# A change to a kernel

A Trainium2 kernel in raw Bass. Each change is traced through the code before it is run; then its result is given, and at the end why.

## The inputs

From the reference program:

~~~python
kernel_name = 'mk_xattn_seq_d2_seqx_r4_4c130d'
~~~

The reference program's inputs, by name, type and shape:

~~~text
x: float32 [4, 512, 512]
ctx_2048: float32 [4, 512, 512]
L0_xattn_ln1_w: float32 [512]
L0_xattn_ln1_b: float32 [512]
L0_xattn_ln2_w: float32 [512]
L0_xattn_ln2_b: float32 [512]
L0_xattn_maa_x: float32 [512]
L0_xattn_maa_w1: float32 [512, 160]
L0_xattn_maa_w2: float32 [5, 32, 512]
L0_xattn_maa_stack: float32 [5, 512]
L0_xattn_time_decay: float32 [512]
L0_xattn_decay_w1: float32 [512, 64]
L0_xattn_decay_w2: float32 [64, 512]
L0_xattn_faaaa: float32 [32, 16]
L0_xattn_Wr: float32 [512, 512]
L0_xattn_Wk: float32 [512, 512]
L0_xattn_Wv: float32 [512, 512]
L0_xattn_Wg: float32 [512, 512]
L0_xattn_Wo: float32 [512, 512]
L0_xattn_gn_w: float32 [512]
L0_xattn_gn_b: float32 [512]
L0_xattn_ffn_maa_k: float32 [512]
L0_xattn_ffn_maa_r: float32 [512]
L0_xattn_ffn_Wk: float32 [512, 512]
L0_xattn_ffn_Wr: float32 [512, 512]
L0_xattn_ffn_Wv: float32 [512, 512]
L1_xattn_ln1_w: float32 [512]
L1_xattn_ln1_b: float32 [512]
L1_xattn_ln2_w: float32 [512]
L1_xattn_ln2_b: float32 [512]
L1_xattn_maa_x: float32 [512]
L1_xattn_maa_w: float32 [512]
L1_xattn_maa_k: float32 [512]
L1_xattn_maa_v: float32 [512]
L1_xattn_maa_r: float32 [512]
L1_xattn_maa_g: float32 [512]
L1_xattn_maa_w1: float32 [512, 160]
L1_xattn_maa_w2: float32 [5, 32, 512]
L1_xattn_time_decay: float32 [512]
L1_xattn_decay_w1: float32 [512, 64]
L1_xattn_decay_w2: float32 [64, 512]
L1_xattn_faaaa: float32 [32, 16, 1]
L1_xattn_Wr: float32 [512, 512]
L1_xattn_Wk: float32 [512, 512]
L1_xattn_Wv: float32 [512, 512]
L1_xattn_Wg: float32 [512, 512]
L1_xattn_Wo: float32 [512, 512]
L1_xattn_gn_w: float32 [512]
L1_xattn_gn_b: float32 [512]
L1_xattn_fmaa_k: float32 [512]
L1_xattn_fmaa_r: float32 [512]
L1_xattn_fWk: float32 [512, 512]
L1_xattn_fWr: float32 [512, 512]
L1_xattn_fWv: float32 [512, 512]
~~~

## The kernel

This version passes the check below. Parts that the changes do not touch are left out, as marked.

~~~python
import numpy as np
import concourse.bass as bass
from concourse import mybir
from contextlib import ExitStack
F32 = mybir.dt.float32
ALU = mybir.AluOpType
ACT = mybir.ActivationFunctionType
P = 128
LAYERS, B, T, C = 2, 4, 512, 512
H, S = 32, 16
CT, TT = C // P, T // P
DM, DD, NF = 32, 64, 5
EPS = 1e-5
VG = 4
GROUPS = S // VG
SLOTS = 3
NGROUP = CT * GROUPS
BW, BK, BR, BV, BG = range(NF)
LN1W, LN1B, MAAX, MAAW, MAAK, MAAR, MAAV, MAAG, TDECAY, UBONUS = range(10)
NVA = 10
MAA = {BW: MAAW, BK: MAAK, BR: MAAR, BV: MAAV, BG: MAAG}
GNW, GNB, LN2W, LN2B, FMK, FMR = range(6)
NVF = 6
WK, WR, WV, WG = range(4)
WO, FK, FR, FV = range(4)
# ... lines 26 to 51 stand in the diff
    def wait(self, engine, it, n):
        engine.wait_ge(self.sem, it * self.per + (n + self.primed))
def build(nc, x, weights_a, weights_f, maa_w1, maa_w2, decay_w1, decay_w2, vectors_a, vectors_f, prev, s0, consts, out):
    ctx = ExitStack()
    with ctx:
        def sb(name, shape):
            return ctx.enter_context(nc.sbuf_tensor(name, shape, F32))
        def flag(name, per=1, primed=0):
            return Flag(ctx.enter_context(nc.semaphore(name)), per, primed)
        wa = sb("wa", [P, 4, CT, C])
        wf = sb("wf", [P, 4, CT, C])
        mw1 = sb("mw1", [P, CT, NF * DM])
        mw2 = sb("mw2", [P, 2, C])
        dw1 = sb("dw1", [P, CT, DD])
        dw2 = sb("dw2", [DD, C])
        va = sb("va", [P, NVA, CT])
        vf = sb("vf", [P, NVF, CT])
        bonus = sb("bonus", [P, CT, P])
        cst = sb("cst", [P, NCONST, P])
        pv = sb("pv", [P, B, 2, CT])
        st0 = sb("st0", [P, B, CT, S])
        xres = sb("xres", [P, TT, C])
        xa = sb("xa", [P, CT, T + 1])
        sx = sb("sx", [P, CT, T])
        mixed = sb("mixed", [P, 4, CT, T])
        hid = sb("hid", [P, T])
        hid4 = sb("hid4", [DM, T])
        dhid = sb("dhid", [DD, T])
        kt = sb("kt", [P, 2, T])
        rt = sb("rt", [P, 2, T])
        vt = sb("vt", [P, 2, T])
        wt = sb("wt", [P, 2, T])
        ring = sb("ring", [P, SLOTS, VG, T])
        states = sb("states", [P, VG, T])
        rk = sb("rk", [P, T])
        uv = sb("uv", [P, T])
        sq = sb("sq", [P, T])
        yn = sb("yn", [P, T])
        stats = sb("stats", [P, TT, 6])
        mv = sb("mv", [P, TT, 2])
        vareps = sb("vareps", [P, TT])
        power = sb("power", [P, TT])
        rstd = sb("rstd", [P, TT])
        eps = sb("eps", [P, 1])
# ... lines 96 to 102 stand in the diff
        sig = mixed[:, 3]
        xk2, xr2, kk, rr = (mixed[:, i] for i in range(4))
        scratch = [rk, uv]
        work = [ctx.enter_context(nc.psum_tensor(f"work{i}", [P, 512], F32)) for i in range(WORK)]
# ... lines 107 to 116 stand in the diff
        bonus_ready = flag("bonus_ready")
        home = flag("home", 16)
        xn_in = flag("xn_in", 16)
        xres_in = flag("xres_in", 16)
        stats_done = flag("stats_done", 2 * TT)
        moments_done = flag("moments_done", 2 * TT)
        vareps_ready = flag("vareps_ready", 2)
        rstd_done = flag("rstd_done", 2)
        normed_ready = flag("normed_ready", 2 * TT)
# ... lines 126 to 132 stand in the diff
        mterm_done = flag("mterm_done", NF * CT)
        mix_ready = flag("mix_ready", NF * CT)
        exp_done = flag("exp_done", CT)
        w_ready = flag("w_ready", CT)
        k_ready = flag("k_ready", CT)
        r_ready = flag("r_ready", CT)
        v_ready = flag("v_ready", CT)
        rk_ready = flag("rk_ready", CT)
        bonus_sum = flag("bonus_sum", CT)
        uv_ready = flag("uv_ready", CT)
        uses = [len(range(s, NGROUP, SLOTS)) for s in range(SLOTS)]
        vb_in = [flag(f"vb_in{s}", uses[s] * VG * 16) for s in range(SLOTS)]
        kv_done = flag("kv_done", NGROUP * 2)
        scan_done = flag("scan_done", NGROUP * VG)
        rs_ready = flag("rs_ready", NGROUP * 3)
        reduced = flag("reduced", NGROUP)
        sq_ready = flag("sq_ready", CT)
        var_ready = flag("var_ready", CT)
        yln_done = flag("yln_done", CT)
        ystd_done = flag("ystd_done", CT)
        yn_ready = flag("yn_ready", CT)
        affine_done = flag("affine_done", CT)
# ... lines 155 to 161 stand in the diff
        xr2_ready = flag("xr2_ready", CT)
# ... lines 163 to 172 stand in the diff
            LEFT["v", c] = v_ready, c + 1
            LEFT["g", c] = gate_ready, c + 1
            LEFT["xc", c] = xc_ready, c + 1
            LEFT["fk", c] = relu_done, c + 1
        for t in range(TT):
            LEFT["wo", t] = xatt_ready, t + 1
            LEFT["fr", t] = rr_ready, t + 1
            LEFT["fv", t] = gated_done, t + 1
        for i in range(2):
            LEFT["maa_hidden", i] = hid_ready, i + 1
        for i, (f, c) in enumerate(MIX_ORDER):
            LEFT["mix", f, c] = mterm_done, i + 1
# ... lines 185 to 191 stand in the diff
            engine.sem_inc(gates_passed.sem, 1)
        def take(engine, it, job):
            full[BANK[job]].wait(engine, it, TURN[job] + 1)
        def spread(c, v):
            rows = vt[:, c % 2]
            step = rows.ap[0][0]
            return bass.AP(rows.tensor, rows.offset + v * step, [[S * step, P // S], [0, S], [1, T]])
        block = ctx.enter_context(nc.Block())
        @block.sync
# ... lines 201 to 212 stand in the diff
                sp.dma_start(vf[:], vectors_f[bass.ds(layer, 1)][0]).then_inc(weights_f_in.sem, 16)
                for i in range(4):
                    sp.dma_start(wf[:, i], weights_f[bass.ds(layer, 1)][0, :, i]).then_inc(weights_f_in.sem, 16)
                with sp.Fori(0, B) as b:
                    it = layer * B + b
                    for j in range(NGROUP):
                        c, q = j // GROUPS, j % GROUPS
                        if q == 0:
                            v_ready.wait(sp, it, c + 1)
                            pass_gate(sp)
                        if j >= SLOTS:
# ... lines 224 to 235 stand in the diff
                take(act, it, job)
                nc.scalar.activation(dst, bank(job)[0:dst.shape[0], :], func, **kw).then_inc(done.sem, 1)
            def leave_w(it, c):
                leave(it, ("w", c), wt[:, c % 2], ACT.Exp, exp_done, bias=va[:, TDECAY, c:c + 1])
                exp_done.wait(act, it, c + 1)
                nc.scalar.activation(wt[:, c % 2], wt[:, c % 2], ACT.Exp, scale=-1.0).then_inc(w_ready.sem, 1)
            def leave_tile(it, name, c, dst, done):
                leave(it, (name, c), dst[:, c % 2], ACT.Identity, done)
            def square(it, c):
                reduced.wait(act, it, GROUPS * (c + 1))
                if c > 0:
                    var_ready.wait(act, it, c)
                nc.scalar.activation(sq[:], py[c % 2][:], ACT.Square).then_inc(sq_ready.sem, 1)
            def deviation(it, c):
                var_ready.wait(act, it, c + 1)
                if c > 0:
                    yz_done.wait(act, it, c)
                nc.scalar.activation(yn[:], pvar[:], ACT.Ln, bias=eps[:, 0:1]).then_inc(yln_done.sem, 1)
                yln_done.wait(act, it, c + 1)
                nc.scalar.activation(yn[:], yn[:], ACT.Exp, scale=-0.5).then_inc(ystd_done.sem, 1)
            def affine(it, c):
# ... lines 257 to 281 stand in the diff
                        if c < CT - 1:
# ... lines 283 to 317 stand in the diff
            act.wait_ge(xn_in.sem, 16 * (1 + LAYERS * B))
        @block.gpsimd
        def _(pool):
# ... lines 321 to 334 stand in the diff
                        xatt_ready.wait(dve, it, t + 1)
                    nc.vector.bn_stats(stats[:, t], src[:, t]).then_inc(stats_done.sem, 1)
                stats_done.wait(dve, it, n + TT)
                pass_gate(dve)
                for t in range(TT):
                    nc.vector.bn_aggr(mv[:, t], stats[:, t]).then_inc(moments_done.sem, 1)
                moments_done.wait(dve, it, n + TT)
# ... lines 342 to 349 stand in the diff
                nc.vector.tensor_tensor(mixed[:, SLOT[f], c], scratch[i % 2][:], xa[:, c, 1:],
                                        ALU.add).then_inc(mix_ready.sem, 1)
            def ynorm(it, c):
                ystd_done.wait(dve, it, c + 1)
                nc.vector.tensor_tensor(yn[:], py[c % 2][:], yn[:], ALU.mult).then_inc(yn_ready.sem, 1)
            def ygate(it, c):
# ... lines 356 to 361 stand in the diff
                vb_in[s].wait(dve, it, (j // SLOTS + 1) * VG * 16)
                for i in range(2):
                    part = ring[:, s, 2 * i:2 * i + 2]
                    nc.vector.tensor_tensor(part, part, kt[:, h:h + 1].broadcast_to([P, 2, T]),
                                            ALU.mult).then_inc(kv_done.sem, 1)
                if q == 0:
                    w_ready.wait(dve, it, c + 1)
                if j > 0:
                    rs_ready.wait(dve, it, 3 * j)
                for i in range(VG):
                    kv_done.wait(dve, it, 2 * j + i // 2 + 1)
                    nc.vector.tensor_tensor_scan(states[:, i], wt[:, h], ring[:, s, i],
                                                 srow[:, c, VG * q + i:VG * q + i + 1],
                                                 ALU.mult, ALU.add).then_inc(scan_done.sem, 1)
                for i in range(2):
                    scan_done.wait(dve, it, VG * j + 2 * i + 2)
                    nc.vector.tensor_tensor(ring[:, s, 2 * i:2 * i + 2, 1:], states[:, 2 * i:2 * i + 2, 0:T - 1],
                                            rt[:, h:h + 1, 1:].broadcast_to([P, 2, T - 1]),
# ... lines 380 to 402 stand in the diff
                            mix_ready.wait(dve, it, i - 1)
                        if (f, c) == (BG, 0):
                            take(dve, it, ("decay_hidden",))
                        nc.vector.scalar_tensor_tensor(scratch[i % 2][:], bank(("mix", f, c))[:], va[:, MAA[f], c:c + 1],
                                                       sx[:, c], ALU.add, ALU.mult).then_inc(mterm_done.sem, 1)
                        if i > 0:
                            mix_add(it, i - 1)
                    mix_add(it, NF * CT - 1)
                    s0_ready.wait(dve, it, 1)
                    for c in range(CT):
                        k_ready.wait(dve, it, c + 1)
                        r_ready.wait(dve, it, c + 1)
                        v_ready.wait(dve, it, c + 1)
                        if c == 0:
                            mix_ready.wait(dve, it, NF * CT)
                        nc.vector.tensor_tensor(rk[:], rt[:, c % 2], kt[:, c % 2], ALU.mult).then_inc(rk_ready.sem, 1)
                        group(it, GROUPS * c)
                        bonus_sum.wait(dve, it, c + 1)
                        if c > 0:
# ... lines 422 to 455 stand in the diff
                        if t >= 2:
                            batch_done.wait(dve, it, t - 1)
                        nc.vector.tensor_tensor(scratch[t % 2][:], bank(("fv", t))[:], rr[:, t], ALU.mult).then_inc(gated_done.sem, 1)
                        gated_done.wait(dve, it, t + 1)
                        nc.vector.tensor_tensor(xres[:, t], xres[:, t], scratch[t % 2][:], ALU.add).then_inc(batch_done.sem, 1)
        @block.tensor
        def _(pe):
            pe.wait_ge(consts_in.sem, 3 * 16)
            def enter(it, job):
# ... lines 465 to 492 stand in the diff
                    enter(it, job)
                    lo = DM * f if f < 4 else 0
                    src = hid if f < 4 else hid4
                    filled(nc.tensor.matmul(bank(job)[:], mw2[lo:lo + DM, f // 4, P * c:P * (c + 1)], src[lo:lo + DM, :],
                                            start=True, stop=True), job)
            def project_w(it, c):
                dhid_ready.wait(pe, it, 1)
                enter(it, ("w", c))
                filled(nc.tensor.matmul(bank(("w", c))[:], dw2[:, P * c:P * (c + 1)], dhid[:], start=True, stop=True), ("w", c))
            def project_tile(it, name, which, f, c):
                mix_ready.wait(pe, it, (MIX_ORDER.index((f, CT - 1)) + 1))
                project(it, (name, c), wa[:, which], mixed[:, SLOT[f]], P * c)
            def reduce(it, j):
                c, q = j // GROUPS, j % GROUPS
                if q == 0 and c >= 2:
                    yn_ready.wait(pe, it, c - 1)
                rs_ready.wait(pe, it, 3 * (j + 1))
                for i in range(VG):
                    ins = nc.tensor.matmul(py[c % 2][:], cst[:, REDUCE + VG * q + i], ring[:, j % SLOTS, i],
                                           start=q == 0 and i == 0, stop=q == GROUPS - 1 and i == VG - 1)
                ins.then_inc(reduced.sem, 1)
            def variance(it, c):
                sq_ready.wait(pe, it, c + 1)
# ... lines 516 to 579 stand in the diff
def program(nc):
    shapes = {
        "x": [B, T, C], "weights_a": [LAYERS, P, 4, CT, C], "weights_f": [LAYERS, P, 4, CT, C],
        "maa_w1": [LAYERS, P, CT, NF * DM], "maa_w2": [LAYERS, P, 2, C], "decay_w1": [LAYERS, P, CT, DD],
        "decay_w2": [LAYERS, DD, C], "vectors_a": [LAYERS, P, NVA, CT], "vectors_f": [LAYERS, P, NVF, CT],
        "prev": [P, B, 2, CT], "s0": [P, B, CT, S], "consts": [P, NCONST, P],
    }
    args = {n: nc.dram_tensor(f"in_{n}", s, F32, kind="ExternalInput").ap() for n, s in shapes.items()}
    out = nc.dram_tensor("out", [B, T, C], F32, kind="ExternalOutput").ap()
    build(nc, *args.values(), out)
def constants():
    row = np.arange(P)
    same = (row[:, None] // S == row[None, :] // S).astype(np.float32)
    m = np.zeros((P, NCONST, P), np.float32)
    m[:, IDENT] = np.eye(P)
    m[:, HMEAN] = same / S
    m[:, CENTRE] = np.eye(P) - same / S
    m[:, HONES] = same
    for v in range(S):
        m[:, REDUCE + v] = same * ((row % S == v)[None, :] - 1.0 / S)
    return m
def kernel(**inputs):
    import concourse.bacc as bacc
    from concourse.bass_utils import run_bass_kernel_spmd
    a = {k: np.asarray(v) for k, v in inputs.items()}
    def both(names0, names1, lay):
        return np.ascontiguousarray(np.stack([lay([a["L0_xattn_" + n] if isinstance(n, str) else n for n in names0]),
                                              lay([a["L1_xattn_" + n] if isinstance(n, str) else n for n in names1])]))
    def rows(w):
        return w.reshape(CT, P, -1).transpose(1, 0, 2)
    def transposed(ws):
        return np.stack([rows(w.T) for w in ws], axis=1)
    def columns(vs):
        return np.stack([v.reshape(CT, P).T for v in vs], axis=1)
    order0, order1 = [1, 0, 3, 2, 4], [0, 1, 3, 2, 4]
    stack = a["L0_xattn_maa_stack"]
    def maa_in(names, order):
        w = a[names].reshape(C, NF, DM)[:, order].reshape(C, NF * DM)
        return rows(w)
    def maa_out(names, order):
        w = a[names][order]
        return np.stack([w[:4].reshape(4 * DM, C), np.concatenate([w[4]] * 4)], axis=1)
    ctx = a["ctx_2048"]
    feeds = {
        "x": a["x"],
        "weights_a": both(["Wk", "Wr", "Wv", "Wg"], ["Wk", "Wr", "Wv", "Wg"], transposed),
        "weights_f": both(["Wo", "ffn_Wk", "ffn_Wr", "ffn_Wv"], ["Wo", "fWk", "fWr", "fWv"], transposed),
        "maa_w1": np.stack([maa_in("L0_xattn_maa_w1", order0), maa_in("L1_xattn_maa_w1", order1)]),
        "maa_w2": np.stack([maa_out("L0_xattn_maa_w2", order0), maa_out("L1_xattn_maa_w2", order1)]),
        "decay_w1": both(["decay_w1"], ["decay_w1"], lambda w: rows(w[0])),
        "decay_w2": both(["decay_w2"], ["decay_w2"], lambda w: w[0]),
        "vectors_a": both(["ln1_w", "ln1_b", "maa_x", stack[1], stack[0], stack[3], stack[2], stack[4], "time_decay", "faaaa"],
                          ["ln1_w", "ln1_b", "maa_x", "maa_w", "maa_k", "maa_r", "maa_v", "maa_g", "time_decay", "faaaa"], columns),
        "vectors_f": both(["gn_w", "gn_b", "ln2_w", "ln2_b", "ffn_maa_k", "ffn_maa_r"],
                          ["gn_w", "gn_b", "ln2_w", "ln2_b", "fmaa_k", "fmaa_r"], columns),
        "prev": ctx[:, :2].reshape(B, 2, CT, P).transpose(3, 0, 1, 2),
        "s0": ctx[:, 2:2 + S].reshape(B, CT, P, S).transpose(2, 0, 1, 3),
# ... lines 637 to 643 left out
~~~

## The check

Each version is built for the chip and then run in the instruction-level simulator with its race detector on. The run must end, and the outputs must be finite and agree with the reference within bounds. A version can fail by a data race, a semaphore race, a deadlock, NaN or inf, wrong values, a read of memory that it has not written, or a refusal by the build. The simulator fills memory that was never written with NaN and refuses most reads of bytes that still belong to an earlier tile. The race detector takes semaphore waits and drains, with what follows from them, as order. Queue order serves between TensorE's matmuls and transposes, except in the row-tile case below; on another engine it does not order a compute instruction's write after an earlier compute instruction's read, whatever the distance. It also counts as data races, when nothing orders them, two engines on one PSUM bank and 32-partition quadrant, reads included; two matmuls from different row tiles of one tiling mode into one bank and quadrant; and two Pool instructions in which different Q7 cores both read or both write the same 16 partitions, the cores being counted from each operand's start partition. A wait on an engine's compute instruction covers its earlier compute instructions. Most reads of SBUF or PSUM bytes last written under another tensor's name are refused, padding included.

## Change 1, to the kernel above

~~~diff
--- before.py
+++ after.py
@@ -26,26 +26,24 @@
 IDENT, HMEAN, CENTRE, HONES, REDUCE = 0, 1, 2, 3, 4
 NCONST = REDUCE + S
 WORK = 4
-JOBS = []
-JOBS += [("xa", c) for c in range(CT)]
-JOBS += [("maa_hidden", 0), ("maa_hidden", 1)]
-JOBS += [("mix", BW, c) for c in range(CT)] + [("mix", BK, c) for c in range(CT)]
-JOBS += [("decay_hidden",)]
-JOBS += [("mix", f, c) for f in (BR, BV, BG) for c in range(CT)]
-for _c in range(CT + 1):
-    if _c < CT:
-        JOBS += [("w", _c), ("k", _c), ("r", _c), ("v", _c)]
-    if _c > 0:
-        JOBS += [("g", _c - 1)]
+MIX_ORDER = [(f, c) for f in (BW, BV, BK, BR, BG) for c in range(CT)]
+def mix_jobs(*branches):
+    return [("mix", f, c) for f in branches for c in range(CT)]
+JOBS = [("maa_hidden", 0), ("maa_hidden", 1)]
+JOBS += mix_jobs(BW, BV) + [("decay_hidden",)] + mix_jobs(BK) + [("w", 0), ("v", 0)]
+JOBS += mix_jobs(BR) + [("k", 0)] + mix_jobs(BG) + [("r", 0)]
+for _c in range(1, CT):
+    JOBS += [("w", _c), ("v", _c), ("k", _c), ("r", _c)] + [("g", _c - 2)] * (_c > 1)
+JOBS += [("g", CT - 2), ("g", CT - 1)]
 JOBS += [("wo", t) for t in range(TT)]
 JOBS += [("xc", c) for c in range(CT)]
 JOBS += [("fk", c) for c in range(CT)]
 JOBS += [("fr", t) for t in range(TT)]
+JOBS += [("xa", c) for c in range(CT)]
 JOBS += [("fv", t) for t in range(TT)]
 BANK = {job: i % WORK for i, job in enumerate(JOBS)}
 TURN = {job: i // WORK for i, job in enumerate(JOBS)}
 PER_BANK = [sum(BANK[j] == b for j in JOBS) for b in range(WORK)]
-MIX_ORDER = [(f, c) for f in (BW, BK, BR, BV, BG) for c in range(CT)]
 class Flag:
     def __init__(self, sem, per, primed=0):
         self.sem, self.per, self.primed = sem, per, primed
@@ -96,7 +94,7 @@
         srow = sb("srow", [P, CT, S])
         xn = ring[:, 1]
         normed = mixed[:, 0]
-        xxx = mixed[:, 1]
+        xxx = mixed[:, 0]
         SLOT = {BK: 0, BR: 1, BV: 2, BW: 3, BG: 3}
         gate = sx
         yg = xa
@@ -107,10 +105,12 @@
         py = [ctx.enter_context(nc.psum_tensor(f"py{i}", [P, 512], F32)) for i in range(2)]
         pbonus = ctx.enter_context(nc.psum_tensor("pbonus", [P, 512], F32))
         pvar = ctx.enter_context(nc.psum_tensor("pvar", [P, 512], F32))
+        first = [py[0], py[1], pbonus, pvar]
         full = [flag(f"work_full{b}", PER_BANK[b]) for b in range(WORK)]
         consts_in = flag("consts_in")
         gates_passed = flag("gates_passed")
         power_ready = flag("power_ready")
+        vectors_a_in = flag("vectors_a_in")
         weights_a_in = flag("weights_a_in")
         weights_f_in = flag("weights_f_in")
         batch_done = flag("batch_done", TT, primed=1)
@@ -126,7 +126,7 @@
         prev_ready = flag("prev_ready", 2)
         s0_ready = flag("s0_ready")
         xa_ready = flag("xa_ready", CT)
-        sx_ready = flag("sx_ready", 2)
+        sx_ready = flag("sx_ready", 2 * CT)
         xxx_ready = flag("xxx_ready", CT)
         hid_ready = flag("hid_ready", 2)
         dhid_ready = flag("dhid_ready")
@@ -155,7 +155,7 @@
         gate_ready = flag("gate_ready", CT, primed=1)
         yz_done = flag("yz_done", CT)
         sig_ready = flag("sig_ready")
-        yg_ready = flag("yg_ready", CT)
+        yg_ready = flag("yg_ready", 3)
         xatt_ready = flag("xatt_ready", TT)
         xc_ready = flag("xc_ready", CT)
         xk2_ready = flag("xk2_ready", CT)
@@ -163,10 +163,11 @@
         relu_done = flag("relu_done", CT)
         kk_ready = flag("kk_ready", CT)
         rr_ready = flag("rr_ready", TT)
-        gated_done = flag("gated_done", TT)
+        gated_done = flag("gated_done", TT, primed=TT)
+        first_turned = flag("first_turned")
         LEFT = {}
         for c in range(CT):
-            LEFT["xa", c] = xa_ready, c + 1
+            LEFT["xa", c] = xa_ready, CT + c + 1
             LEFT["w", c] = exp_done, c + 1
             LEFT["k", c] = k_ready, c + 1
             LEFT["r", c] = r_ready, c + 1
@@ -185,7 +186,7 @@
         LEFT["decay_hidden",] = dhid_ready, 1
         out_t = out.rearrange("b (i p) c -> b p i c", p=P)
         x_t = x.rearrange("b (i p) c -> b p i c", p=P)
-        DMAS_A, DMAS_F = 5 + 4, 1 + 4
+        DMAS_A, DMAS_F = 4 + 4, 1 + 4
         def bank(job):
             return work[BANK[job]]
         def pass_gate(engine):
@@ -201,12 +202,13 @@
         def _(sp):
             for tile, src in ((cst, consts), (pv, prev), (st0, s0)):
                 sp.dma_start(tile[:], src).then_inc(consts_in.sem, 16)
+            sp.dma_start(va[:], vectors_a[0]).then_inc(vectors_a_in.sem, 16)
             with sp.Fori(0, LAYERS) as layer:
                 gate_ready.wait(sp, layer * B, 0)
                 pass_gate(sp)
-                for tile, src in ((va, vectors_a), (mw1, maa_w1), (mw2, maa_w2), (dw1, decay_w1), (dw2, decay_w2)):
+                for tile, src in ((mw1, maa_w1), (mw2, maa_w2), (dw1, decay_w1), (dw2, decay_w2)):
                     sp.dma_start(tile[:], src[bass.ds(layer, 1)][0]).then_inc(weights_a_in.sem, 16)
-                for i in range(4):
+                for i in (WV, WK, WR, WG):
                     sp.dma_start(wa[:, i], weights_a[bass.ds(layer, 1)][0, :, i]).then_inc(weights_a_in.sem, 16)
                 batch_done.wait(sp, layer * B, 0)
                 pass_gate(sp)
@@ -224,12 +226,14 @@
                             reduced.wait(sp, it, j - SLOTS + 1)
                         for i in range(VG):
                             sp.dma_start(ring[:, j % SLOTS, i], spread(c, VG * q + i)).then_inc(vb_in[j % SLOTS].sem, 16)
+                gate_ready.wait(sp, layer * B + B, 0)
+                pass_gate(sp)
+                sp.dma_start(va[:], vectors_a[bass.ds((layer + 1) % LAYERS, 1)][0]).then_inc(vectors_a_in.sem, 16)
+            sp.wait_ge(vectors_a_in.sem, 16 * (LAYERS + 1))
         @block.scalar
         def _(act):
             nc.scalar.nop().then_inc(gate_ready.sem, 1)
             act.dma_start(xn, x_t[0]).then_inc(xn_in.sem, 16)
-            for b in range(B):
-                act.dma_start(out[b], x[b]).then_inc(home.sem, 16)
             act.wait_ge(consts_in.sem, 3 * 16)
             act.wait_ge(power_ready.sem, 2)
             def leave(it, job, dst, func, done, **kw):
@@ -257,25 +261,31 @@
                 yn_ready.wait(act, it, c + 1)
                 nc.scalar.activation(yn[:], yn[:], ACT.Identity, scale=vf[:, GNW, c:c + 1],
                                      bias=vf[:, GNB, c:c + 1]).then_inc(affine_done.sem, 1)
+            def xa_tiles(it, row, banks, full_of, ready, vectors, weight, bias):
+                full_of(0)
+                nc.scalar.copy(xa[:, :, 0], row).then_inc(prev_ready.sem, 1)
+                for c in range(CT):
+                    full_of(c)
+                    nc.scalar.activation(xa[:, c, 1:], banks[c][:], ACT.Identity, scale=vectors[:, weight, c:c + 1],
+                                         bias=vectors[:, bias, c:c + 1]).then_inc(ready.sem, 1)
+            act.wait_ge(vectors_a_in.sem, 16)
+            xa_tiles(0, pv[:, 0, 1], first, lambda c: act.wait_ge(first_turned.sem, c + 1), xa_ready, va, LN1W, LN1B)
+            for b in range(B):
+                act.dma_start(out[b], x[b]).then_inc(home.sem, 16)
             with act.Fori(0, LAYERS) as layer:
-                act.wait_ge(weights_a_in.sem, layer * (16 * DMAS_A) + 16 * DMAS_A)
-                act.wait_ge(weights_f_in.sem, layer * (16 * DMAS_F) + 16 * DMAS_F)
                 with act.Fori(0, B) as b:
                     it = layer * B + b
                     nc.scalar.copy(srow[:], st0[:, bass.ds(b, 1)][:, 0]).then_inc(s0_ready.sem, 1)
-                    nc.scalar.copy(xa[:, :, 0], pv[:, bass.ds(b, 1)][:, 0, 1]).then_inc(prev_ready.sem, 1)
-                    for c in range(CT):
-                        leave(it, ("xa", c), xa[:, c, 1:], ACT.Identity, xa_ready,
-                              scale=va[:, LN1W, c:c + 1], bias=va[:, LN1B, c:c + 1])
                     leave(it, ("maa_hidden", 0), hid[:], ACT.Tanh, hid_ready)
                     leave(it, ("maa_hidden", 1), hid4[:], ACT.Tanh, hid_ready)
                     leave(it, ("decay_hidden",), dhid[:], ACT.Tanh, dhid_ready)
                     home.wait(act, it, 16 * B)
                     act.dma_start(xres[:], out_t[bass.ds(b, 1)][0]).then_inc(xres_in.sem, 16)
                     leave_w(it, 0)
+                    leave_tile(it, "v", 0, vt, v_ready)
                     leave_tile(it, "k", 0, kt, k_ready)
                     leave_tile(it, "r", 0, rt, r_ready)
-                    leave_tile(it, "v", 0, vt, v_ready)
+                    act.wait_ge(weights_f_in.sem, layer * (16 * DMAS_F) + 16 * DMAS_F)
                     for c in range(CT):
                         if c > 0:
                             square(it, c - 1)
@@ -283,35 +293,39 @@
                             if c > 0:
                                 rs_ready.wait(act, it, 3 * GROUPS * c)
                             leave_w(it, c + 1)
+                            leave_tile(it, "v", c + 1, vt, v_ready)
+                        else:
+                            leave(it, ("g", c - 1), gate[:, c - 1], ACT.Identity, gate_ready)
+                        if c > 0:
+                            deviation(it, c - 1)
+                        if c < CT - 1:
                             leave_tile(it, "k", c + 1, kt, k_ready)
                         else:
                             leave(it, ("g", c), gate[:, c], ACT.Identity, gate_ready)
-                        if c > 0:
-                            deviation(it, c - 1)
-                        if c < CT - 1:
-                            leave_tile(it, "r", c + 1, rt, r_ready)
+                            gate_ready.wait(act, it, CT)
+                            nc.scalar.activation(sig, gate[:], ACT.Sigmoid).then_inc(sig_ready.sem, 1)
                         if c > 0:
                             affine(it, c - 1)
                         if c < CT - 1:
-                            leave_tile(it, "v", c + 1, vt, v_ready)
-                            leave(it, ("g", c), gate[:, c], ACT.Identity, gate_ready)
-                    gate_ready.wait(act, it, CT)
-                    nc.scalar.activation(sig, gate[:], ACT.Sigmoid).then_inc(sig_ready.sem, 1)
+                            leave_tile(it, "r", c + 1, rt, r_ready)
+                            if c > 0:
+                                leave(it, ("g", c - 1), gate[:, c - 1], ACT.Identity, gate_ready)
                     square(it, CT - 1)
                     act.dma_start(xn, out_t[bass.ds((b + 1) % B, 1)][0]).then_inc(xn_in.sem, 16)
                     deviation(it, CT - 1)
                     affine(it, CT - 1)
-                    take(act, it, ("xc", 0))
-                    nc.scalar.copy(xa[:, :, 0], pv[:, bass.ds(b, 1)][:, 0, 0]).then_inc(prev_ready.sem, 1)
-                    for c in range(CT):
-                        leave(it, ("xc", c), xa[:, c, 1:], ACT.Identity, xc_ready,
-                              scale=vf[:, LN2W, c:c + 1], bias=vf[:, LN2B, c:c + 1])
+                    xa_tiles(it, pv[:, bass.ds(b, 1)][:, 0, 0], [bank(("xc", c)) for c in range(CT)],
+                             lambda c: take(act, it, ("xc", c)), xc_ready, vf, LN2W, LN2B)
                     for c in range(CT):
                         leave(it, ("fk", c), kk[:, c], ACT.Relu, relu_done)
                         relu_done.wait(act, it, c + 1)
                         nc.scalar.activation(kk[:, c], kk[:, c], ACT.Square).then_inc(kk_ready.sem, 1)
                     for t in range(TT):
                         leave(it, ("fr", t), rr[:, t], ACT.Sigmoid, rr_ready)
+                    act.wait_ge(vectors_a_in.sem, (it + 1) // B * 16 + 16)
+                    xr2_ready.wait(act, it, CT)
+                    xa_tiles(it, pv[:, bass.ds((b + 1) % B, 1)][:, 0, 1], [bank(("xa", c)) for c in range(CT)],
+                             lambda c: take(act, it, ("xa", c)), xa_ready, va, LN1W, LN1B)
                     batch_done.wait(act, it, TT)
                     act.dma_start(out_t[bass.ds(b, 1)][0], xres[:]).then_inc(home.sem, 16)
             act.wait_ge(home.sem, 16 * (B + LAYERS * B))
@@ -321,14 +335,15 @@
             nc.gpsimd.memset(power[:], -0.5).then_inc(power_ready.sem, 1)
             nc.gpsimd.memset(eps[:], EPS).then_inc(power_ready.sem, 1)
             pool.wait_ge(power_ready.sem, 2)
-            with pool.Fori(0, 2 * LAYERS * B) as i:
+            with pool.Fori(0, 2 * LAYERS * B + 1) as i:
                 pool.wait_ge(vareps_ready.sem, i + 1)
                 nc.gpsimd.tensor_tensor(rstd[:], vareps[:], power[:], ALU.pow).then_inc(rstd_done.sem, 1)
         @block.vector
         def _(dve):
             nc.vector.nop().then_inc(batch_done.sem, 1)
+            nc.vector.nop().then_inc(gated_done.sem, TT)
             dve.wait_ge(consts_in.sem, 3 * 16)
-            def normalise(it, half, src):
+            def normalise(it, half, src, dst):
                 n = half * TT
                 for t in range(TT):
                     if half:
@@ -342,8 +357,20 @@
                 nc.vector.tensor_scalar(vareps[:], mv[:, :, 1], EPS, None, ALU.add).then_inc(vareps_ready.sem, 1)
                 rstd_done.wait(dve, it, half + 1)
                 for t in range(TT):
-                    nc.vector.tensor_scalar(normed[:, t], src[:, t], mv[:, t, 0:1], rstd[:, t:t + 1],
+                    nc.vector.tensor_scalar(dst[:, t], src[:, t], mv[:, t, 0:1], rstd[:, t:t + 1],
                                             ALU.subtract, ALU.mult).then_inc(normed_ready.sem, 1)
+            def shift(it, half, c):
+                nc.vector.tensor_tensor(sx[:, c], xa[:, c, 0:T], xa[:, c, 1:], ALU.subtract).then_inc(sx_ready.sem, 1)
+            def blend(dst, c, weight, done):
+                nc.vector.scalar_tensor_tensor(dst[:, c], sx[:, c], weight, xa[:, c, 1:], ALU.mult, ALU.add).then_inc(done.sem, 1)
+            def shift_and_blend(it, half, dst, vectors, weight, done):
+                for c in range(CT + 1):
+                    if c < CT:
+                        (xc_ready if half else xa_ready).wait(dve, it, c + 1)
+                        shift(it, half, c)
+                    if c > 0:
+                        sx_ready.wait(dve, it, half * CT + c)
+                        blend(dst, c - 1, vectors[:, weight, c - 1:c], done)
             def mix_add(it, i):
                 f, c = MIX_ORDER[i]
                 mterm_done.wait(dve, it, i + 1)
@@ -356,6 +383,11 @@
                 affine_done.wait(dve, it, c + 1)
                 gate_ready.wait(dve, it, c + 1)
                 nc.vector.tensor_tensor(yg[:, c, 1:], yn[:], gate[:, c], ALU.mult).then_inc(yz_done.sem, 1)
+            def ysilu(it, lo, hi):
+                if lo == 0:
+                    sig_ready.wait(dve, it, 1)
+                yz_done.wait(dve, it, hi)
+                nc.vector.tensor_tensor(yg[:, lo:hi, 1:], yg[:, lo:hi, 1:], sig[:, lo:hi], ALU.mult).then_inc(yg_ready.sem, 1)
             def group(it, j):
                 c, q = j // GROUPS, j % GROUPS
                 s, h = j % SLOTS, c % 2
@@ -380,23 +412,20 @@
                                             ALU.mult).then_inc(rs_ready.sem, 1)
                 nc.vector.tensor_scalar(ring[:, s, :, 0], srow[:, c, VG * q:VG * q + VG], rt[:, h, 0:1], None,
                                         ALU.mult).then_inc(rs_ready.sem, 1)
+            def first_half(it):
+                xn_in.wait(dve, it, 16)
+                normalise(it, 0, xn, xn)
+            def second_half(it):
+                prev_ready.wait(dve, it, 1)
+                shift_and_blend(it, 0, xxx, va, MAAX, xxx_ready)
+            first_half(0)
+            second_half(0)
             with dve.Fori(0, LAYERS) as layer:
-                dve.wait_ge(weights_a_in.sem, layer * (16 * DMAS_A) + 16 * DMAS_A)
-                dve.wait_ge(weights_f_in.sem, layer * (16 * DMAS_F) + 16 * DMAS_F)
                 for c in range(CT):
                     nc.vector.tensor_scalar(bonus[:, c], cst[:, HONES], va[:, UBONUS, c:c + 1], None,
                                             ALU.mult).then_inc(bonus_ready.sem, 1)
                 with dve.Fori(0, B) as b:
                     it = layer * B + b
-                    xn_in.wait(dve, it, 16)
-                    normalise(it, 0, xn)
-                    prev_ready.wait(dve, it, 1)
-                    xa_ready.wait(dve, it, CT)
-                    nc.vector.tensor_tensor(sx[:], xa[:, :, 0:T], xa[:, :, 1:], ALU.subtract).then_inc(sx_ready.sem, 1)
-                    sx_ready.wait(dve, it, 1)
-                    for c in range(CT):
-                        nc.vector.scalar_tensor_tensor(xxx[:, c], sx[:, c], va[:, MAAX, c:c + 1], xa[:, c, 1:],
-                                                       ALU.mult, ALU.add).then_inc(xxx_ready.sem, 1)
                     for i, (f, c) in enumerate(MIX_ORDER):
                         take(dve, it, ("mix", f, c))
                         if i >= 2:
@@ -422,34 +451,32 @@
                             reduced.wait(dve, it, GROUPS * c)
                         nc.vector.tensor_tensor(uv[:], pbonus[:], vt[:, c % 2], ALU.mult).then_inc(uv_ready.sem, 1)
                         group(it, GROUPS * c + 1)
+                        group(it, GROUPS * c + 2)
                         if c > 0:
                             ynorm(it, c - 1)
-                        group(it, GROUPS * c + 2)
+                        if c == CT - 1:
+                            ysilu(it, 0, CT - 2)
+                        group(it, GROUPS * c + 3)
                         if c > 0:
                             ygate(it, c - 1)
-                        group(it, GROUPS * c + 3)
-                    sig_ready.wait(dve, it, 1)
-                    for c in range(CT - 1):
-                        yz_done.wait(dve, it, c + 1)
-                        nc.vector.tensor_tensor(yg[:, c, 1:], yg[:, c, 1:], sig[:, c], ALU.mult).then_inc(yg_ready.sem, 1)
+                    ysilu(it, CT - 2, CT - 1)
                     ynorm(it, CT - 1)
                     ygate(it, CT - 1)
-                    yz_done.wait(dve, it, CT)
-                    nc.vector.tensor_tensor(yg[:, CT - 1, 1:], yg[:, CT - 1, 1:], sig[:, CT - 1],
-                                            ALU.mult).then_inc(yg_ready.sem, 1)
+                    ysilu(it, CT - 1, CT)
                     xres_in.wait(dve, it, 16)
                     for t in range(TT):
                         take(dve, it, ("wo", t))
                         nc.vector.tensor_tensor(xres[:, t], bank(("wo", t))[:], xres[:, t], ALU.add).then_inc(xatt_ready.sem, 1)
-                    normalise(it, 1, xres)
+                    normalise(it, 1, xres, normed)
                     prev_ready.wait(dve, it, 2)
-                    xc_ready.wait(dve, it, CT)
-                    nc.vector.tensor_tensor(sx[:], xa[:, :, 0:T], xa[:, :, 1:], ALU.subtract).then_inc(sx_ready.sem, 1)
-                    sx_ready.wait(dve, it, 2)
-                    for dst, vector, ready in ((xk2, FMK, xk2_ready), (xr2, FMR, xr2_ready)):
-                        for c in range(CT):
-                            nc.vector.scalar_tensor_tensor(dst[:, c], sx[:, c], vf[:, vector, c:c + 1], xa[:, c, 1:],
-                                                           ALU.mult, ALU.add).then_inc(ready.sem, 1)
+                    dve.wait_ge(weights_f_in.sem, layer * (16 * DMAS_F) + 16 * DMAS_F)
+                    shift_and_blend(it, 1, xk2, vf, FMK, xk2_ready)
+                    for c in range(CT):
+                        blend(xr2, c, vf[:, FMR, c:c + 1], xr2_ready)
+                    first_half(it + 1)
+                    dve.wait_ge(vectors_a_in.sem, (it + 1) // B * 16 + 16)
+                    take(dve, it, ("fk", CT - 1))
+                    second_half(it + 1)
                     for t in range(TT):
                         take(dve, it, ("fv", t))
                         rr_ready.wait(dve, it, t + 1)
@@ -465,28 +492,42 @@
                 if TURN[job] > 0:
                     done, n = LEFT[JOBS[JOBS.index(job) - WORK]]
                     done.wait(pe, it, n)
+                else:
+                    name, t = [j for j in JOBS if BANK[j] == BANK[job]][-1]
+                    assert name == "fv"
+                    gated_done.wait(pe, it, t + 1 - TT)
             def filled(ins, job):
                 ins.then_inc(full[BANK[job]].sem, 1)
-            def project(it, job, weight, src, column, width=P):
+            def project(it, job, weight, src, column, width=P, ready=None):
                 enter(it, job)
                 for i in range(CT):
+                    if ready:
+                        ready.wait(pe, it, i + 1)
                     ins = nc.tensor.matmul(bank(job)[0:width, :], weight[:, i, column:column + width], src[:, i],
                                            start=i == 0, stop=i == CT - 1)
                 filled(ins, job)
-            def project_tokens(it, job, weight, src, t):
-                enter(it, job)
-                for i in range(CT):
+            def project_tokens(it, job, weight, src, t, tiles=range(CT)):
+                if tiles[0] == 0:
+                    enter(it, job)
+                for i in tiles:
                     ins = nc.tensor.matmul(bank(job)[:], src[:, i, P * t:P * (t + 1)], weight[:, i],
                                            start=i == 0, stop=i == CT - 1)
-                filled(ins, job)
-            def transposes(it, name, half):
-                normed_ready.wait(pe, it, (half + 1) * TT)
-                for c in range(CT):
-                    enter(it, (name, c))
-                    for t in range(TT):
-                        ins = nc.tensor.transpose(bank((name, c))[:, P * t:P * (t + 1)], normed[:, t, P * c:P * (c + 1)],
-                                                  cst[:, IDENT])
-                    filled(ins, (name, c))
+                if tiles[-1] == CT - 1:
+                    filled(ins, job)
+            def transposes(src, banks, before, after):
+                for t in range(TT):
+                    for c in range(CT):
+                        before(t, c)
+                        ins = nc.tensor.transpose(banks[c][:, P * t:P * (t + 1)], src[:, t, P * c:P * (c + 1)], cst[:, IDENT])
+                        if t == TT - 1:
+                            ins.then_inc(after(c), 1)
+            def transpose_jobs(it, name, ready, src):
+                def before(t, c):
+                    if c == 0:
+                        ready(t)
+                    if t == 0:
+                        enter(it, (name, c))
+                transposes(src, [bank((name, c)) for c in range(CT)], before, lambda c: full[BANK[name, c]].sem)
             def mixes(it, f):
                 for c in range(CT):
                     job = ("mix", f, c)
@@ -516,64 +557,71 @@
                 if c > 0:
                     yln_done.wait(pe, it, c)
                 nc.tensor.matmul(pvar[:], cst[:, HMEAN], sq[:], start=True, stop=True).then_inc(var_ready.sem, 1)
+            def recurrence_bonus(it, c):
+                rk_ready.wait(pe, it, c + 1)
+                if c > 0:
+                    uv_ready.wait(pe, it, c)
+                nc.tensor.matmul(pbonus[:], bonus[:, c], rk[:], start=True, stop=True).then_inc(bonus_sum.sem, 1)
+            transposes(xn, first, lambda t, c: normed_ready.wait(pe, 0, t + 1) if c == 0 else None, lambda c: first_turned.sem)
             with pe.Fori(0, LAYERS) as layer:
                 pe.wait_ge(weights_a_in.sem, layer * (16 * DMAS_A) + 16 * DMAS_A)
-                pe.wait_ge(weights_f_in.sem, layer * (16 * DMAS_F) + 16 * DMAS_F)
                 pe.wait_ge(bonus_ready.sem, layer * CT + CT)
                 pass_gate(pe)
                 with pe.Fori(0, B) as b:
                     it = layer * B + b
-                    transposes(it, "xa", 0)
-                    xxx_ready.wait(pe, it, CT)
-                    project(it, ("maa_hidden", 0), mw1, xxx, 0)
+                    xxx_ready.wait(pe, it, 1)
+                    project(it, ("maa_hidden", 0), mw1, xxx, 0, ready=xxx_ready)
                     project(it, ("maa_hidden", 1), mw1, xxx, P, DM)
                     hid_ready.wait(pe, it, 2)
                     mixes(it, BW)
-                    mixes(it, BK)
+                    mixes(it, BV)
                     mix_ready.wait(pe, it, CT)
                     project(it, ("decay_hidden",), dw1, mixed[:, SLOT[BW]], 0, DD)
-                    for f in (BR, BV, BG):
-                        mixes(it, f)
+                    mixes(it, BK)
                     project_w(it, 0)
+                    project_tile(it, "v", WV, BV, 0)
+                    mixes(it, BR)
                     project_tile(it, "k", WK, BK, 0)
+                    mixes(it, BG)
                     project_tile(it, "r", WR, BR, 0)
-                    project_tile(it, "v", WV, BV, 0)
                     for c in range(CT):
                         more = c < CT - 1
-                        rk_ready.wait(pe, it, c + 1)
-                        if c > 0:
-                            uv_ready.wait(pe, it, c)
-                        nc.tensor.matmul(pbonus[:], bonus[:, c], rk[:], start=True, stop=True).then_inc(bonus_sum.sem, 1)
+                        recurrence_bonus(it, c)
                         reduce(it, GROUPS * c)
                         if c > 0:
                             variance(it, c - 1)
                         if more:
                             project_w(it, c + 1)
-                            project_tile(it, "k", WK, BK, c + 1)
+                            project_tile(it, "v", WV, BV, c + 1)
                         else:
-                            project_tile(it, "g", WG, BG, c)
+                            project_tile(it, "g", WG, BG, c - 1)
                         reduce(it, GROUPS * c + 1)
                         uv_ready.wait(pe, it, c + 1)
                         nc.tensor.matmul(py[c % 2][:], cst[:, CENTRE], uv[:], start=False, stop=False)
                         if more:
-                            project_tile(it, "r", WR, BR, c + 1)
+                            project_tile(it, "k", WK, BK, c + 1)
+                        else:
+                            project_tile(it, "g", WG, BG, c)
                         reduce(it, GROUPS * c + 2)
                         if more:
-                            project_tile(it, "v", WV, BV, c + 1)
+                            project_tile(it, "r", WR, BR, c + 1)
+                            if c > 0:
+                                project_tile(it, "g", WG, BG, c - 1)
                         reduce(it, GROUPS * c + 3)
-                        if more:
-                            project_tile(it, "g", WG, BG, c)
-                    variance(it, CT - 1)
-                    yg_ready.wait(pe, it, CT)
-                    for t in range(TT):
-                        project_tokens(it, ("wo", t), wf[:, WO], yg[:, :, 1:], t)
-                    transposes(it, "xc", 1)
-                    xk2_ready.wait(pe, it, CT)
+                    pe.wait_ge(weights_f_in.sem, layer * (16 * DMAS_F) + 16 * DMAS_F)
+                    for tiles, n in ((range(CT - 2), 1), (range(CT - 2, CT - 1), 2), (range(CT - 1, CT), 3)):
+                        yg_ready.wait(pe, it, n)
+                        for t in range(TT):
+                            project_tokens(it, ("wo", t), wf[:, WO], yg[:, :, 1:], t, tiles)
+                            if n == 1 and t == 0:
+                                variance(it, CT - 1)
+                    transpose_jobs(it, "xc", lambda t: normed_ready.wait(pe, it, TT + t + 1), normed)
                     for c in range(CT):
-                        project(it, ("fk", c), wf[:, FK], xk2, P * c)
+                        project(it, ("fk", c), wf[:, FK], xk2, P * c, ready=xk2_ready if c == 0 else None)
                     xr2_ready.wait(pe, it, CT)
                     for t in range(TT):
                         project_tokens(it, ("fr", t), wf[:, FR], xr2, t)
+                    transpose_jobs(it, "xa", lambda t: normed_ready.wait(pe, it + 1, t + 1), xn)
                     kk_ready.wait(pe, it, CT)
                     for t in range(TT):
                         project_tokens(it, ("fv", t), wf[:, FV], kk, t)
~~~

### Trace

1. Hunks in order.
 - `JOBS`, `MIX_ORDER`: new job order, banks and turns; "xa" moves to before "fv".
 - `xxx` moves to `mixed[:, 0]`.
 - `first` names py0, py1, pbonus and pvar; new flag `vectors_a_in`; new `sx_ready` and `yg_ready` counts.
 - `gated_done` primed by TT; `first_turned`; `LEFT["xa", c]` becomes CT + c + 1; DMAS_A becomes 8.
 - SP: `va` gets its own prologue load and one load per layer end.
 - ACT: `xa_tiles`, prologue, later home copies, new leave order.
 - Pool: one more trip.
 - DVE: in-place normalise of `xn`, `shift_and_blend`, `ysilu`, LN1 of the next batch moved before "fv".
 - PE: transposes with t outermost, split "wo", new project order.

2. Job count: 2 maa + 8 + 1 + 4 + 2 + 4 + 1 + 4 + 1 = 27; the c loop adds 4 + 5 + 5 = 41; two g make 43; wo 43-46, xc 47-50, fk 51-54, fr 55-58, xa 59-62, fv 63-66. Banks 0 to 2 have 17 jobs, bank 3 has 16, and `PER_BANK` counts each. The fv banks are 3, 0, 1, 2, so the last job on every bank is an fv and the assert holds.

3. TURN 0: bank 0 ends in fv1, so `gated_done.wait(pe, it, t + 1 - TT)` is it·4 + 2. Trip 0 is met by the priming of 4. Trip 1 needs 6 = 4 + two gated products, which is fv1 read. DVE's own wait adds the priming too. The nop increments by 4 rather than 1; the Trainium skill lists compute semaphores as increments of 1, so this is a small build doubt. No printed line refuses it.

4. PE order against JOBS and ACT order. PE: maa, BW, BV, decay, BK, w0, v0, BR, k0, BG, r0; then w, v, k, r per c with g0 in c=1, g1 in c=2, g2 and g3 in c=3. This equals JOBS. ACT leaves w0, v0, k0, r0, then w1 v1 k1 r1, w2 v2 k2 r2 g0, and so on, also equal.

5. Do the mixes block? `mix_ready` 4 needs mterm 4 (BV0), already issued by PE. v0 needs `mix_ready` 8, so mterm 8 = BK0, issued. k0 needs 12, so BR0, issued. r0 needs 16, so BG0, issued. BR2 (index 19) reuses the bank of w0 and BG3 (index 25) that of k0; ACT leaves both without needing later PE work. No cycle here.

6. Middle trip c=1. DVE runs group 4, 5, 6, then `ynorm(0)`, group 7, `ygate(0)`. `ynorm(0)` needs deviation(0), which follows square(0), w2 and v2; PE issues these after reduce 4 and variance 0. Group 6 needs SP's load at j=6, which waits reduced 4. r2 and g0 follow reduce 6, after group 6. `ygate(0)` then finds affine 1 and gate 1. At c=2, reduce 8 waits yn_ready 1, already coming.

7. Trip c=3. `ysilu(it, 0, CT - 2)` waits sig_ready: ACT leaves g2, deviation 2, g3, sigmoid. g3 stands on PE after reduce 13 and uv, both before. yz_done 2 is met by ygate(1). Group 15 then runs, and affine(2) has its yn. At the tail, `variance(it, CT - 1)` sits after the first wo part, which needs only yg_ready 1; sq_ready 4 needs reduced 16. `ynorm(3)` then gets its deviation, so the third `yg_ready` comes. The four open wo groups lie in banks 3, 0, 1, 2, each with one start.

8. Tile reuse: v(c+1) is now written early. `rs_ready.wait(act, it, 3 * GROUPS * c)` precedes w and v and means all groups of c-1 ended; their `vb_in` waits mean SP's reads of that vt slot ended.

9. Does `xk2` overwrite `normed`, both `mixed[:, 0]`, too soon? `blend(0)` follows `xc_ready` 2, after transpose (t=3, c=1), so token tile 0 has been read for all c. `blend(2)` and `blend(3)` follow xc_ready 4, after the last transpose. Closed.

10. Does `xxx` for it+1 overwrite xk2 under PE? `take(dve, it, ("fk", CT - 1))` follows the last fk matmul. BK writes the slot later, after mix jobs that follow maa on PE.

11. DVE write after its own read: `shift` of it+1 writes `sx` after `blend(xr2)` read it. `xa_ready` is waited, and ACT reached it through `xr2_ready.wait(act, it, CT)`; this also protects `xa`. In half 1, sx replaces gate: yz_done 4 was waited and sig_ready covers ACT. `mv` rewritten by `first_half(it + 1)` after half 1's reads: xc_ready comes from transposes that waited normed_ready.

12. Scratch: the next trip's first mterm writes `rk`, read by the last adds. ACT waits `batch_done` TT before the next maa_hidden leave, which the mix and its take follow.

13. `xn` in ring slot 1: loaded after square(3), so reduced 16 holds. DVE normalises in place with equal addresses, bn_stats finished by `stats_done`. SP's next write to slot 1 waits v_ready of it+1, behind the xa transposes on PE.

14. Counts. prev_ready: prologue 1, xc 2it+2, xa 2it+3; waits agree. xa_ready: (it+2)·4 after trip it, and `LEFT` asks it·4 + 4 + c + 1. normed_ready: prologue 4, then TT + t + 1 and it+1. sx_ready: 8 per trip. Pool: 1 + 2·8 = 17 trips and 17 vareps. xn_in: 9 loads, end wait 16·9.

15. `va`: loads at start and two layer ends = 48. DVE and ACT wait 16 for it 0-2, 32 at it 3, 48 at it 7. Reload waits all gates of the layer, after w biases, mterms and bonus reads; each earlier load was waited on that path, so counts cannot mix. Layer 1's bonus follows the wait for 32. SP loads `va` before its batch_done wait, so no cycle.

16. `weights_f_in` waits stand before affine (ACT), xk2 (DVE) and wo (PE); mw1, mw2, dw1, dw2 and wa are read only by PE, which waits `weights_a_in`. Home copies: `home.wait(act, it, 16 * B)` still stands before any read of out.

17. Prologue banks: each is read only after its last transpose, `first_turned` c+1. PE's next writes there follow xxx_ready, hence those reads. pv is covered by consts_in.

18. Weighing: nothing found fails. The riskiest access is xk2 over `normed`, closed by `xc_ready` waited one tile ahead; the remaining doubts are the nop's increment of 4, the `//` in a wait value and the unseen lines. The forecast is a pass.

Verdict before the run: it passes the check (chance of passing: 82 in 100).

### Result

The version passed the check.

## Why change 1 passed

A near version failed with a data race:

~~~text
PsumBankConflict: PSUM bank conflict (core 0): Activation READ(work3) and the earlier PE WRITE(work3) both use PSUM bank 3, partitions 0-31, and nothing orders them: the earlier instruction is PE instruction #276 and engine Activation is only synchronized with PE instructions through #269.
Prior Instruction I-2117 :  PE Matmult out=[dt.float32@work3_set:[[512, 128], [1, 512]]] in=[dt.float32@wf_set+7680:[[8192, 128], [1, 512]], dt.float32@mixed_set+5632:[[8192, 128], [1, 128]]] start_tensor_calc=False stop_tensor_calc=True tile_size=(128, 128) tile_position=(0, 0)  update:S[work_full3]++1
[cut]
~~~

From that version to this one:

~~~diff
--- before.py
+++ after.py
@@ -168,5 +168,5 @@
         LEFT = {}
         for c in range(CT):
-            LEFT["xa", c] = xa_ready, c + 1
+            LEFT["xa", c] = xa_ready, CT + c + 1
             LEFT["w", c] = exp_done, c + 1
             LEFT["k", c] = k_ready, c + 1
~~~

The place where the near version breaks is the work-bank handover from "xa" to "fv". "xa" now sits at jobs 59-62 and "fv" at 63-66, so each `("fv", t)` reuses the bank of `("xa", t)`, and `enter` waits on `LEFT["xa", t]`.

`xa_ready` gains CT = 4 per trip, and the prologue `xa_tiles` has already added 4. Trip `it` therefore begins at 4·it + 4. `CT + c + 1` asks for 4·it + 5 to 4·it + 8, which only this trip's ACT reads supply.

The near version's `c + 1` asks for 4·it + 1 to 4·it + 4, already met before the trip. `kk_ready.wait(pe, it, CT)` does not help, since ACT makes kk before it reads the xa banks.

The message fits. `wf_set+7680` is FV with i = 3 (6144 + 1536), `mixed_set+5632` is kk with i = 3 and t = 0, and work3 is 63 mod 4. The other side is an ACT read of work3, likely that of `("xa", 0)`. Synchronisation through #269 fits its last transpose: three more transposes and four matmuls reach #276.

The rule is the checker's and the Trainium skill's: two engines on one PSUM bank and quadrant need order. The skill adds that collisions give wrong data. The near version on a chip: not run.

The trace in hindsight. The forecast was right. Step 14 decided it: after trip `it` the count is (it+2)·4, and "`LEFT` asks it·4 + 4 + c + 1". Recounted, that wait includes the prologue's 4, exactly the term that the near version lacks. Step 2 gives the job indices that pair "xa" with "fv" on a bank, but no step says what that wait guards. Step 18 names xk2 over `normed` as riskiest; the near run shows the fv banks are another such place.



The pass settles, for this build and simulator, the doubts in steps 3 and 18: the nop's increment of TT = 4 and the `//` in a wait value. The remark on unseen lines in step 18 rested on no count.

To carry over. When a software-pipelined change runs one stage in a prologue, check that every wait on that stage's semaphore, including one held in a bank-reuse table, counts the prologue's increments; otherwise the previous round's increments satisfy it and the next writer enters the PSUM bank too early.
